# A change to a kernel

A Trainium2 kernel in raw Bass. Each change is traced through the code before it is run; then its result is given, and at the end why.

## The inputs

From the reference program:

~~~python
kernel_name = 'mk_conv_preact_d4_conv_nchw16_02b452'
~~~

The reference program's inputs, by name, type and shape:

~~~text
x: float32 [4, 16, 512, 512]
L0_conv_blk1_w1: float32 [1, 3, 5, 5]
L0_conv_blk1_b1: float32 [1]
L0_conv_blk1_w2: float32 [1, 3, 5, 5]
L0_conv_blk1_b2: float32 [1]
L0_conv_blk1_w3: float32 [1, 3, 5, 5]
L0_conv_blk1_b3: float32 [1]
L0_conv_blk1_a: float32 []
L0_conv_blk1_b: float32 []
L0_conv_blk1_c: float32 []
L0_conv_blk2_w1: float32 [1, 3, 5, 5]
L0_conv_blk2_b1: float32 [1]
L0_conv_blk2_w2: float32 [1, 3, 5, 5]
L0_conv_blk2_b2: float32 [1]
L0_conv_blk2_w3: float32 [1, 3, 5, 5]
L0_conv_blk2_b3: float32 [1]
L0_conv_blk2_a: float32 []
L0_conv_blk2_b: float32 []
L0_conv_blk2_c: float32 []
L1_conv_weight_int8: float32 [16, 16, 3, 3]
L1_conv_scale_weight: float32 [16]
L1_conv_bias: float32 [16]
L3_conv_w_real: float32 [16, 16, 3, 3]
L3_conv_w_imag: float32 [16, 16, 3, 3]
L3_conv_b_real: float32 [16]
L3_conv_b_imag: float32 [16]
~~~

## The kernel

This version passes the check below. Parts that the changes do not touch are left out, as marked.

~~~python
from contextlib import ExitStack
from dataclasses import dataclass
import numpy as np
import concourse.bass as bass
from concourse import mybir
F32 = mybir.dt.float32
F16 = mybir.dt.float16
ALU = mybir.AluOpType
ACT = mybir.ActivationFunctionType
AX = mybir.AxisListType
NB, NC, NH, NW = 4, 16, 512, 512
PAD = 8
PW = NW + 2 * PAD
RW = 2 * PW
YP = 2 * RW
# ... lines 16 to 21 left out
def split16(a):
    hi = a.astype(np.float16)
    return hi, (a - hi.astype(np.float64)).astype(np.float16)
def constants():
# ... lines 26 to 28 left out
    def slot(row, chan):
        place = row + (32, 4, 4, 4, 4, 4, 4, 8)[row // 4 + 2]
# ... lines 31 to 52 left out
    pt = np.zeros((128, 64), np.float32)
    th = 2 * np.pi / NW
    for p in range(128):
        r, ch = p // 16, p % 16
        rep[ch, p] = 1
        pt[p, r] = 1
# ... lines 59 to 63 left out
        pt[p, 27] = NH if r == 0 else 0
# ... lines 65 to 80 left out
    for pi in range(2):
        for k in range(2):
            win = 2 * (128 * k + np.arange(128)) + pi
# ... lines 84 to 97 left out
    hi, lo = split16(phi)
# ... lines 99 to 121 left out
        self.sem, self.n = sem, 0
# ... lines 123 to 126 left out
def dram(t, off, ap):
    return bass.AP(tensor=t.tensor, offset=t.offset + off, ap=ap)
# ... lines 129 to 133 left out
class Kernel:
    def __init__(self, nc, top, a, k, out):
        self.nc, self.top, self.a, self.k, self.out = nc, top, a, k, out
        self.x = a["x"]
        self.xs = nc.dram_tensor("xs", (NB, NC // 2 + 1, NH, 2, RW), F16).ap()
        self.ys = nc.dram_tensor("ys", (NB, NC // 2 + 1, NH, 2, RW), F16).ap()
        self.x1 = nc.dram_tensor("x1", (NB, 128, NC, 4, NW), F32).ap()
        self.x2 = nc.dram_tensor("x2", (NB, 128, NC, 4, NW), F32).ap()
        self.x3 = nc.dram_tensor("x3", (NB, 128, NC, 4, NW), F32).ap()
# ... lines 143 to 145 left out
        self.pt = sb(top, "pt", [128, 64], F32)
        self.cscale = sb(top, "cscale", [128, 2], F32)
        self.cbias = sb(top, "cbias", [128, 2], F32)
        self.wq = sb(top, "wq", [128, 2, 3, 128], F16)
        self.whq = sb(top, "whq", [128, 2, 2, 128], F16)
        self.swq = sb(top, "swq", [128, 2], F32)
        self.bf = sb(top, "bf", [128, NC], F32)
        self.gm = sb(top, "gm", [128, 6, 96], F32)
        self.vm = sb(top, "vm", [48, 2, 6, 48], F16)
        self.sv = sb(top, "sv", [128, 2], F32)
# ... lines 156 to 166 left out
    def sem(self, name):
        return self.top.enter_context(self.nc.semaphore(name))
# ... lines 169 to 171 left out
        self.sem = sem
# ... lines 173 to 175 left out
    def step(self, v, ins):
        self.tick(ins)
        v.wait_ge(self.sem, self.tick.n)
        return self.tick.n
def root(v, ch, s_root, n_root, ve, sq, r0, t, var, r, eps):
    at = ch.step(v, v.tensor_scalar(ve, var, eps, None, ALU.add))
# ... lines 182 to 188 left out
def root_step(s, ch_sem, at, s_root, ve, sq):
    s.wait_ge(ch_sem, at)
    s.activation(sq, ve, ACT.Sqrt).then_inc(s_root, 1)
def inverse(v, ch, s_root, n_root, tot, c2, col):
    at = ch.step(v, v.tensor_scalar(c2[:, 1:2], tot, 1e-30, None, ALU.max))
    v.wait_ge(s_root, n_root)
    ch.step(v, v.reciprocal(c2[:, 3:4], c2[:, 2:3]))
    ch.step(v, v.tensor_scalar(col[:, 0:1], c2[:, 3:4], WS, None, ALU.mult))
    ch.step(v, v.reciprocal(col[:, 1:2], col[:, 0:1]))
    return at
# ... lines 199 to 219 left out
def layer0(K):
    nc, a, k, top = K.nc, K.a, K.k, K.top
    sb, ps, sem = K.sb, K.ps, K.sem
    xs, ys, x, x1 = K.xs, K.ys, K.x, K.x1
    f_t, rstd, ones, pt = K.f_t, K.rstd, K.ones, K.pt
    cscale, cbias, wq, swq, gm, vm, sv, blhs = K.cscale, K.cbias, K.wq, K.swq, K.gm, K.vm, K.sv, K.blhs
    NU = NB * 16
    NG = 8 * NB
    with ExitStack() as ctx:
        xin = [sb(ctx, f"a_x{i}", [128, 2, 2048], F32) for i in range(2)]
# ... lines 230 to 233 left out
        ast = sb(ctx, "a_st", [128, 8, 6], F32)
        am = sb(ctx, "a_mv", [128, 1, 2], F32)
        amm = sb(ctx, "a_mr", [128, 2], F32)
        ap = ps(ctx, "a_p", [128, 512])
        rep = sb(ctx, "rep", [16, 128], F32)
        w16 = sb(ctx, "w16", [16, 3, 144], F32)
        rp = sb(ctx, "rp", [128, 3, 144], F32)
        qf = sb(ctx, "qf", [128, 3, 128], F32)
        ur = sb(ctx, "ur", [128, 6, 16, 3], F32)
        ui = sb(ctx, "ui", [128, 6, 16, 3], F32)
        vf = sb(ctx, "vf", [48, 6, 48], F32)
        c2b = sb(ctx, "c2b", [128, 16], F32)
        tfb = sb(ctx, "tfb", [128, 288], F32)
# ... lines 247 to 251 left out
        yt = [sb(ctx, f"c_y{i}", [128, 4, 2, PW], F16) for i in range(2)]
        st = sb(ctx, "c_st", [128, 8, 6], F32)
        win = [sb(ctx, "c_w0", [128, 16, RW], F16)]
# ... lines 255 to 268 left out
        win.append(sb(ctx, "c_w1", [128, 16, RW], F16))
        near = [sb(ctx, f"c_n{i}", [128, 4, PW], F16) for i in range(2)]
        twice = [sb(ctx, f"c_2{i}", [128, 4, PW], F16) for i in range(2)]
        pp = ps(ctx, "c_p", [128, 4, 512])
# ... lines 273 to 278 stand in the diff
        c_xd = [sem(f"c_xd{i}") for i in range(2)]
        c_1d = [sem(f"c_1d{i}") for i in range(2)]
        c_pe, c_act, c_hi, c_lo, c_pad, c_bn, c_mm, c_ag = (sem("c_" + n) for n in ("pe", "act", "hi", "lo", "pad", "bn", "mm", "ag"))
        w_c, w_f, w_t, w_sel, w_hi, w_wn = (sem("w_" + n) for n in ("c", "f", "t", "sel", "hi", "wn"))
        c_nh, c_nl, c_2a, c_2b, c_2c, c_z = (sem("c_" + n) for n in ("nh", "nl", "2a", "2b", "2c", "z"))
        w_td = [sem(f"w_td{i}") for i in range(2)]
        ch = Chain(a_v)
        mark = {}
        def place(u):
            blk, r = divmod(u, NU)
            b, q = divmod(r, 16)
# ... lines 290 to 298 stand in the diff
            blk, b, p, half = place(u)
# ... lines 300 to 313 stand in the diff
            rows_in(e, u, g)
            if n >= 2:
                e.wait_ge(c_pe, n - 1)
            return win[u % 2][:, 4 * g:4 * g + 4]
        def table_of(u):
            return u - 60 if 0 <= u - 60 < 64 else None
        def xwin(u):
# ... lines 321 to 329 stand in the diff
            if z is None:
                return p3[:, var, :, 0:288].rearrange("p h (c b d) -> p b d h c", b=2, d=9)[:, blk]
            return wc[0][:, blk, z, var].rearrange("p d (h c) -> p d h c", h=2)
        pads = [(slice(0, PAD), slice(2 * PAD, PAD, -1)), (slice(PAD + NW, PW), slice(PW - PAD - 2, PW - 2 * PAD - 2, -1))]
        d0 = f_t[0][:, 0:1]
        ve, sq, r0, t0 = (z[:, 0:1] for z in f_t[2:6])
# ... lines 336 to 347 stand in the diff
                    ch.step(v, v.tensor_tensor(d0, am[:, :, 0], amm[:, 0:1], ALU.subtract))
                    mark["d", i] = ch.step(v, v.scalar_tensor_tensor(d0, d0, d0, am[:, :, 1], ALU.mult, ALU.add))
                def v2(i):
                    v.wait_ge(a_p, 2 * i + 2)
                    ch.step(v, v.tensor_scalar(f_t[1][:, 0:1], ap[:, 1:2], 1.0 / 128, None, ALU.mult))
                    mark["rt", i] = root(v, ch, a_rt, i + 1, ve, sq, r0, t0, f_t[1][:, 0:1], rstd[:, 0:1], EPS5)
                    ch.step(v, v.tensor_scalar(amm[:, 1:2], rstd[:, 0:1], GS, None, ALU.mult))
# ... lines 355 to 365 stand in the diff
                        for to, fr, n in runs:
                            mark["we"] = ch.step(v, v.tensor_tensor(
                                we[:, :, d, to:to + n], wd[:, :, d, fr:fr + n], over(pv[0:15, :, d:d + 1], [[8, 2], [0, n]]), ALU.mult))
                def square():
# ... lines 370 to 373 left out
                    mark["sum"] = ch.step(v, v.tensor_reduce(c2[0:27, 0:2], sq_, AX.X, ALU.add))
# ... lines 375 to 389 left out
                def norms():
# ... lines 391 to 395 left out
                    ch.step(v, v.tensor_reduce(cbias[:, :], c6, AX.X, ALU.add))
                    for blk in range(2):
                        v.wait_ge(w_hi, 6)
                        for var in range(3):
                            mark["wc"] = ch.step(v, v.tensor_tensor(*(wide(blk, z, var) for z in (1, None, 0)), ALU.subtract))
                rr = rp[:, 1, :].rearrange("p (o y x) -> p y o x", y=3, x=3)
                rj = rp[:, 2, :].rearrange("p (o y x) -> p y o x", y=3, x=3)
                def tt(o, i0, i1, op):
                    return ch.step(v, v.tensor_tensor(o, i0, i1, op))
                def ts(o, i0, s, op=ALU.mult, s2=None, op2=None):
                    if op2 is None:
                        return ch.step(v, v.tensor_scalar(o, i0, s, s2, op))
                    return ch.step(v, v.tensor_scalar(o, i0, s, s2, op, op2))
                def six(u_r, u_i, outs):
                    ts(outs[0], u_r[:, :, 1], 1.0)
                    ts(outs[1], u_i[:, :, 1], -1.0)
                    tt(outs[2], u_r[:, :, 0], u_r[:, :, 2], ALU.add)
                    tt(outs[3], u_i[:, :, 0], u_i[:, :, 2], ALU.add)
# ... lines 414 to 457 stand in the diff
                    ts(neg, m2, -1.0)
                    ts(ur[q, 3], rr[q, 2], m1)
                    ch.step(v, v.scalar_tensor_tensor(ur[q, 3], rj[q, 2], neg, ur[q, 3], ALU.mult, ALU.add))
                    ts(ui[q, 3], rj[q, 2], m1)
                    ch.step(v, v.scalar_tensor_tensor(ui[q, 3], rr[q, 2], m2, ui[q, 3], ALU.mult, ALU.add))
                    ts(ur[q, 4], rr[q, 0], m0)
                    ts(ui[q, 4], rj[q, 0], m0)
                    ts(ur[q, 5], rj[q, 0], m0)
                    ts(ui[q, 5], rr[q, 0], m0, ALU.mult, -1.0, ALU.mult)
                    for t in range(3):
                        six(ur[q, 3 + t], ui[q, 3 + t], [vf[:, f, 16 * t:16 * t + 16] for f in range(6)])
                    ts(vf[:, :, :], vf[:, :, :], sv[q, 0:1])
                    ch.step(v, v.tensor_copy(vm[:, 0], vf[:, :, :]))
                    tt(vm[:, 1], vf[:, :, :], vm[:, 0], ALU.subtract)
                    ts(blhs[:, :], blhs[:, :], sv[0:2, 0:1], ALU.mult, GS, ALU.mult)
                    ts(sv[:, 1:2], sv[:, 1:2], 1.0 / GS)
                    v.wait_ge(w_c, 16)
                def table(ht, z):
                    w0 = 8 * ht + 4 * z
                    src = [gm[:, t, :].rearrange("p (f a o) -> p f a o", a=2, o=16)[:, :, 0] if z == 0 else
                           gm[:, t, 16:96].rearrange("p (f o) -> p f o", o=16) for t in range(3)]
                    m0, m1 = (mw[z][:, r].rearrange("p (f o) -> p f o", o=16) for r in range(2))
                    v.scalar_tensor_tensor(m0, src[1], chs[:, z, 0, ht:ht + 1], src[0], ALU.mult, ALU.add).then_inc(w_f, 1)
                    v.wait_ge(w_f, w0 + 1)
                    v.scalar_tensor_tensor(m1, src[2], chs[:, z, 1, ht:ht + 1], m0, ALU.mult, ALU.add).then_inc(w_f, 1)
# ... lines 483 to 487 left out
                    v.tensor_tensor(mwh[z][:, 1], mw[z][:, 1], mwh[z][:, 0], ALU.subtract).then_inc(w_f, 1)
                def low(u, g):
                    n = 4 * u + g
                    y, tl = yt[u % 2], tt_[n % 3]
                    hi, lo = y[:, g, 0, PAD:PAD + NW], y[:, g, 1, PAD:PAD + NW]
                    v.wait_ge(c_hi, n + 1)
                    v.scalar_tensor_tensor(lo, tl[:, :], YS, hi, ALU.mult, ALU.subtract).then_inc(c_lo, 1)
                def total(u, g):
                    blk, b, p, half = place(u)
# ... lines 497 to 500 left out
                    v.tensor_tensor(xw[:, g, :], tl[:, :], xw[:, g, :], ALU.add).then_inc(c_lo, 1)
# ... lines 502 to 504 left out
                    v.bn_stats(st[:, 4 * half + g, :], xw[:, g, :]).then_inc(c_bn, 1)
                def extremes(u, g):
                    c = 4 * (u - NU) + g
                    v.tensor_reduce(K.x1max[:, c:c + 1], xwin(u)[:, g, :], AX.X, ALU.max).then_inc(c_mm, 1)
                    v.tensor_reduce(K.x1min[:, c:c + 1], xwin(u)[:, g, :], AX.X, ALU.min).then_inc(c_mm, 1)
                def gather(u):
                    blk, b, p, half = place(u)
                    r = u - NU
                    if half == 1:
                        v.wait_ge(c_bn, 4 * (r + 1))
                        v.bn_aggr(K.mv1[:, r // 2, :], st[:, :, :].rearrange("p a b -> p (a b)")).then_inc(c_ag, 1)
                def copies(n):
                    w = four_rows(v, n)
                    v.tensor_copy(near[n % 2][0:96], w[0:96, :, 0:PW]).then_inc(c_nh, 1)
                    v.tensor_copy(near[n % 2][96:128], w[64:96, :, PW:RW]).then_inc(c_nl, 1)
                    if n < 4 * NU:
                        v.tensor_copy(twice[n % 2][0:64], w[0:64, :, PW:RW]).then_inc(c_2a, 1)
# ... lines 522 to 537 stand in the diff
                    for g in range(4):
                        if 4 * u + g + 1 < 8 * NU:
# ... lines 540 to 552 stand in the diff
                        if blk:
                            extremes(u, g)
# ... lines 555 to 557 left out
            def _(p):
                def p0(i):
                    p.wait_ge(a_v, mark["m", i])
                    p.matmul(ap[:, 0:1], ones[:, :], am[:, :, 0], start=True, stop=True).then_inc(a_p, 1)
                def p1_(i):
                    p.wait_ge(a_v, mark["d", i])
                    p.matmul(ap[:, 1:2], ones[:, :], d0, start=True, stop=True).then_inc(a_p, 1)
                def products(u, g):
                    blk, b, pr, half = place(u)
                    n = 4 * u + g
                    pg, buf, wu = pp[:, n % 4, :], win[half], wc[pr % 2]
# ... lines 569 to 573 left out
                    def four(weights, source, at, start=False, stop=False):
                        for j in range(4):
                            bk = 4 * g + j
                            var = 0 if (half, bk) == (0, 0) else (2 if (half, bk) == (1, 15) else 1)
                            t = p.matmul(pg[32 * j:32 * j + 32, :], weights[:, var], source[:, j, at:at + NW],
# ... lines 579 to 592 stand in the diff
                        p.wait_ge(w_wn, 12)
                    wnear = wn[pr % 2][:, blk]
                    p.wait_ge(c_nh, n + 1)
                    p.wait_ge(c_nl, n + 1)
                    for e, di in enumerate((2, 3, 5, 6)):
                        four(wnear[:, :, e], near[n % 2], PAD + DX[di])
                    p.wait_ge(*((c_2c, n - 4 * NU + 1) if blk else (c_2a, n + 1)))
                    p.wait_ge(c_2b, n + 1)
                    four(wnear[:, :, 4], twice[n % 2], PAD - 2)
                    t = four(wnear[:, :, 5], twice[n % 2], PAD - 1, stop=True)
                    t.then_inc(c_pe, 1)
                p0(0)
                p1_(0)
                p0(1)
                p1_(1)
                p.wait_ge(w_ld, 320)
                p.wait_ge(a_v, mark["we"])
# ... lines 610 to 612 left out
                p.wait_ge(a_v, mark["sum"])
                p.matmul(p1[:, 32:34], ones[0:27, :], c2[0:27, 0:2], start=True, stop=True).then_inc(w_p, 1)
                p.wait_ge(w_sel, 16)
                p.wait_ge(a_v, mark["cch"])
                for var in range(3):
                    for col in range(32):
                        t = p.matmul(p3[:, var, col // 16, 18 * (col % 16):18 * (col % 16) + 18], sel[:, var, col, :],
                                     cch[:, :], start=True, stop=True)
                t.then_inc(w_p, 1)
                p0(2)
                p1_(2)
                p.wait_ge(a_v, mark["wc"])
# ... lines 625 to 646 stand in the diff
                    s.wait_ge(c_pe, n + 1)
                    if n >= 3:
# ... lines 649 to 651 left out
                def high(u, g):
                    n = 4 * u + g
                    s.wait_ge(c_act, n + 1)
# ... lines 655 to 661 stand in the diff
                    s.activation(twice[n % 2][64:128, :, PAD - 2:PAD - 1 + NW], w[0:64, :, PW + PAD + 1:PW + PAD + 2 + NW], ACT.Copy).then_inc(c_2b, 1)
                    if n >= 4 * NU:
                        s.activation(twice[n % 2][0:64, :, PAD - 2:PAD - 1 + NW], w[0:64, :, PW + PAD - 2:PW + PAD - 1 + NW], ACT.Copy).then_inc(c_2c, 1)
                for blk in range(2):
                    pre = f"L0_conv_blk{blk + 1}_"
                    for d, nm in enumerate("abc"):
                        s.dma_start(wd[:, blk, d, :], a[f"{pre}w{d + 1}"].rearrange("a k y x -> (a k y) x")).then_inc(w_ld, 16)
                        s.dma_start(pv[:, blk, d:d + 1], dram(a[pre + nm], 0, [[0, 128], [1, 1]])).then_inc(w_ld, 16)
                        s.dma_start(pv[:, blk, 3 + d:4 + d], dram(a[f"{pre}b{d + 1}"], 0, [[0, 128], [1, 1]])).then_inc(w_ld, 16)
                s.dma_start(emb[:, :, :], k["emb"]).then_inc(w_ld, 16)
# ... lines 672 to 680 stand in the diff
                    for var in range(3):
                        s.activation(wide(blk, 0, var), wide(blk, None, var), ACT.Copy).then_inc(w_hi, 1)
                s.wait_ge(a_v, mark["wc"])
                copies(0)
# ... lines 685 to 710 stand in the diff
                    q.wait_ge(w_f, 8 * ht + 4 * z + 4)
                    if ht >= 2 and z == 0:
                        q.wait_ge(w_td[ht % 2], 16 * (ht // 2))
                    for l in range(2):
                        row = over(pt[:, 28:32], [[0, 3], [1, 4], [0, 16]])
                        if z == 0:
                            q.tensor_tensor(wx[:, l], over(mwh[0][:, l, :], [[16, 3], [0, 4], [1, 16]]), row, ALU.mult).then_inc(w_t, 1)
                            continue
                        q.tensor_tensor(wx[:, l], over(mwh[1][:, l, :], [[32, 3], [0, 4], [1, 16]]), row, ALU.mult).then_inc(w_t, 1)
                        q.tensor_tensor(mt[:, l], over(mwh[1][:, l, 16:80], [[16, 4], [0, 8], [1, 16]]),
                                        over(pt[:, 32:40], [[0, 4], [1, 8], [0, 16]]), ALU.mult).then_inc(w_t, 1)
                def near_weights(blk, to, done):
                    hi = wc[0][:, blk, 0]
                    for z, (rows, of, e, d) in enumerate(((slice(0, 96), slice(0, 96), 0, 2), (slice(0, 96), slice(0, 96), 2, 5),
                                                          (slice(96, 128), slice(64, 96), 0, 2), (slice(96, 128), slice(64, 96), 2, 5),
                                                          (slice(0, 64), slice(0, 64), 4, 2), (slice(64, 128), slice(0, 64), 4, 5))):
# ... lines 727 to 734 stand in the diff
                q.wait_ge(a_v, mark["wc"])
                q.memset(win[1][:, 15, :], 0.0).then_inc(c_z, 1)
# ... lines 737 to 744 stand in the diff
                            hv = yt[u % 2][:, g]
                            q.wait_ge(c_lo, 4 * u + g + 1)
                            for to, fr in pads:
                                q.tensor_copy(hv[:, :, to], hv[:, :, fr]).then_inc(c_pad, 1)
            @block.sync
            def _(e):
# ... lines 751 to 766 stand in the diff
                    if u >= 2:
                        e.wait_ge(c_pe, 4 * (u - 2) + g + 2)
                    elif u == 1 and g == 0:
                        e.wait_ge(a_v, mark["wc"])
                    if u < 2 and (first or last):
                        e.wait_ge(c_z, u + 1)
                    if blk:
# ... lines 774 to 802 stand in the diff
                    blk, b, p, half = place(u)
                    for m in range(2):
                        e.dma_start(dram(x1[b], (2 * p + m) * 4 * NW + (2 * half + g // 2) * NW + g % 2 * 64 * 4 * NC * NW,
                                         [[4 * NC * NW, 64], [1, NW]]), xwin(u)[m::2, g]).then_inc(c_1d[u % 2], 16)
# ... lines 807 to 811 left out
                e.dma_start(rep[:, :], k["rep"]).then_inc(w13_ld, 16)
                e.dma_start(pt[:, :], k["pt"]).then_inc(w13_ld, 16)
                e.dma_start(w16[:, 0, :].rearrange("i (o t) -> i o t", o=16), a["L1_conv_weight_int8"].rearrange("o i y x -> i o (y x)")).then_inc(w13_ld, 16)
                for j, nm in ((1, "L3_conv_w_real"), (2, "L3_conv_w_imag")):
                    e.dma_start(w16[:, j, :], a[nm].rearrange("i o y x -> i (o y x)")).then_inc(w13_ld, 16)
                for nm, j in (("L1_conv_scale_weight", 0), ("L1_conv_bias", 1)):
                    e.dma_start(swq[:, j:j + 1], dram(a[nm], 0, [[0, 8], [1, 16], [1, 1]])).then_inc(w13_ld, 16)
                e.dma_start(K.bf[:, :], dram(a["L1_conv_bias"], 0, [[0, 128], [1, 16]])).then_inc(w13_ld, 16)
                e.dma_start(chs[:, :, :, :], k["chs"]).then_inc(w_c, 16)
# ... lines 821 to 829 stand in the diff
                load_x(3)
                e.wait_ge(w_wn, 12)
                for q in range(2):
                    e.dma_start(wall[1][q:128:2, :], wall[0][1 - q:128:2, :]).then_inc(w_sw, 16)
                for u in range(2 * NU):
                    blk, b, p, half = place(u)
                    late = u < NU and u % 16 == 2 or u == 0
# ... lines 837 to 844 stand in the diff
                            load(u + 2, 0)
                            load(u + 2, 2)
# ... lines 847 to 854 left out
                        if n in loads_x:
                            load_x(loads_x[n][0], (loads_x[n][1],))
# ... lines 857 to 861 left out
def layer1(K, F):
    nc, k = K.nc, K.k
    sb, ps, sem = K.sb, K.ps, K.sem
    f_t, rstd, mean, ones, pt = K.f_t, K.rstd, K.mean, K.ones, K.pt
    swq, wq, whq, xin, d_io = K.swq, K.wq, K.whq, F.ring, F.io
# ... lines 867 to 869 left out
    with ExitStack() as ctx:
# ... lines 871 to 893 left out
        d_id, d_v, d_p, d_rt, d_n, d_r, d_q, d_h, d_pe, d_x, d_bn, d_ag = (
            sem("d_" + n) for n in ("idl", "v", "p", "rt", "n", "r", "q", "h", "pe", "x", "bn", "ag"))
        ch = Chain(d_v)
        mark = {}
        with nc.Block() as block:
            @block.vector
            def _(v):
                def close(n):
# ... lines 902 to 907 left out
                    v.scalar_tensor_tensor(xj, pp[:, 4 * (i % 2) + j, :], sm[:, 3:4], xj, ALU.mult, ALU.add).then_inc(d_x, 1)
# ... lines 909 to 912 left out
                def measure(n):
# ... lines 914 to 919 left out
                    v.bn_stats(s[:, 4 * g + j, :], xin[i % NXD][:, j, :]).then_inc(d_bn, 1)
                    if (g, j) == (15, 3):
                        v.wait_ge(d_bn, n + 1)
                        v.bn_aggr(mv[:, b, :], s[:, :, :].rearrange("p a b -> p (a b)")).then_inc(d_ag, 1)
# ... lines 924 to 932 left out
                ve, sq, r0, t = (z[:, 0:32] for z in f_t[2:6])
# ... lines 934 to 1027 left out
            def _(s):
                def scale_in(i):
# ... lines 1030 to 1033 left out
                    s.activation(tq[i % NR][:, :, :], xin[i % NXD][:, :, :], ACT.Identity, bias=qb[:, b:b + 1], scale=qr[:, b:b + 1]).then_inc(d_n, 1)
# ... lines 1035 to 1044 left out
                ve, sq = (z[:, 0:32] for z in f_t[2:4])
# ... lines 1046 to 1068 left out
            def _(e):
# ... lines 1070 to 1072 left out
                def load(i):
# ... lines 1074 to 1076 left out
                    e.dma_start(xin[i % NXD][:, :, :].rearrange("p a w -> p (a w)"), item(K.x1, i)).then_inc(d_io[i % NXD], 16)
                def load_plane(i):
# ... lines 1079 to 1081 left out
                    e.dma_start(xin[r % NXD][:, :, :].rearrange("p a w -> p (a w)"),
                                dram(K.x2[0], 4 * i * NW, [[4 * NC * NW, 128], [1, 4 * NW]])).then_inc(d_io[r % NXD], 16)
                def store(i):
                    e.wait_ge(d_x, 4 * (i + 1))
                    e.dma_start(item(K.x2, i), xin[i % NXD][:, :, :].rearrange("p a w -> p (a w)")).then_inc(d_io[i % NXD], 16)
# ... lines 1087 to 1133 left out
def layer2(K, F):
    nc, k = K.nc, K.k
    sb, ps, sem = K.sb, K.ps, K.sem
    f_t, rstd, mean = K.f_t, K.rstd, K.mean
    x2, x3 = K.x2, K.x3
    xin, e_io = F.ring, F.io
# ... lines 1140 to 1142 left out
    with ExitStack() as ctx:
# ... lines 1144 to 1149 left out
        v0 = [sb(ctx, f"e_v0{i}", [128, NW], F32) for i in range(2)]
# ... lines 1151 to 1160 left out
        ch = Chain(e_v)
        mark = {}
        def cols(j):
            return max(0, 128 * j - 8), min(512, 128 * j + 136)
        with nc.Block() as block:
            @block.vector
            def _(v):
# ... lines 1168 to 1191 left out
                v3, v2 = nb[:, :].rearrange("p (b c) -> p b c", c=NC), nb[:, :].rearrange("p (t c) -> p t c", c=2)
# ... lines 1193 to 1214 left out
                ve, sq, r0, t = (z[:, 0:32] for z in f_t[2:6])
# ... lines 1216 to 1368 left out
def layer3(K, F):
    nc, k, out = K.nc, K.k, K.out
    sb, ps, sem = K.sb, K.ps, K.sem
    f_t, rstd, mean, pt = K.f_t, K.rstd, K.mean, K.pt
    gm, vm, sv, blhs, x3 = K.gm, K.vm, K.sv, K.blhs, K.x3
    cs, ci, hil, phi, id16, bmov = F.cs, F.ci, F.hil, F.phi, F.id16, F.bmov
    NXF, LAG = 20, 6
    NI = NB + 64 * NB
    passes = ((0, 0), (1, 0), (0, 1))
    with ExitStack() as ctx:
        fm = sb(ctx, "f_m", [128, 2, 4], F32)
        fr = sb(ctx, "f_r", [128, 2, 4], F32)
        one = sb(ctx, "f_one", [128, 1], F32)
        xin = [sb(ctx, f"f_x{i}", [128, NW], F32) for i in range(NXF)]
# ... lines 1383 to 1388 left out
        wq = [w[:, 384:768].rearrange("p (l f n) -> p l f n", l=2, f=3) for w in wt]
# ... lines 1390 to 1398 left out
        P = ps(ctx, "f_P", [128, 4, 512])
# ... lines 1400 to 1406 left out
        ch = Chain(f_v)
        mark = {}
# ... lines 1409 to 1412 left out
        def place(i):
            s_, b = divmod(i, NB)
            return hl[s_ % 3][:, :, b], qh[s_ % 3][:, :, b]
# ... lines 1416 to 1423 left out
        with nc.Block() as block:
            @block.vector
            def _(v):
# ... lines 1427 to 1434 left out
                def wave(i, j):
                    n, row = item(i)[2], i >= NB
                    cc_, k_ = ci if row else cs, kk[i // NB % 2][:, i % NB]
                    src, dst, off, op = ((P[0:n, 1], t1[i % 3], 0, ALU.subtract), (P[0:n, 2 + i % 2], t2[i % 2], 4, ALU.add))[j]
# ... lines 1439 to 1489 left out
            def _(p):
# ... lines 1491 to 1535 left out
                def half(i, f, bank, l, wl, of_q, start, stop):
# ... lines 1537 to 1746 left out
def build(nc, a, k, out):
    with ExitStack() as top:
        K = Kernel(nc, top, a, k, out)
        layer0(K)
        F = Tables(
# ... lines 1752 to 1783 left out
~~~

## The check

Each version is built for the chip and then run in the instruction-level simulator with its race detector on. The run must end, and the outputs must be finite and agree with the reference within bounds. A version can fail by a data race, a semaphore race, a deadlock, NaN or inf, wrong values, a read of memory that it has not written, or a refusal by the build. The simulator fills memory that was never written with NaN and refuses most reads of bytes that still belong to an earlier tile.

## Change 1, to the kernel above

~~~diff
--- before.py
+++ after.py
@@ -273,6 +273,7 @@
         pq = ap[:, 16:512]
         w_ld, w_p, w_rt, w13_ld, w13_p, w13_rt, a_v = (sem(n) for n in ("w0_ld", "w0_p", "w0_rt", "w13_ld", "w13_p", "w13_rt", "a_v"))
         a_ld = [sem(f"a_ld{i}") for i in range(2)]
+        a_s1 = [sem(f"a_s1{i}") for i in range(2)]
         a_sd, a_bn, a_p, a_rt, a_g, a_hi, a_lo, a_pad, w_sw = (sem("a_" + n) for n in ("sd", "bn", "p", "rt", "g", "hi", "lo", "pad", "sw"))
         c_ld = [[sem(f"c_ld{i}{j}") for j in range(2)] for i in range(2)]
         c_yd = [sem(f"c_yd{i}") for i in range(2)]
@@ -290,9 +291,10 @@
             return blk, b, q // 2, q % 2
         def first_group(i):
             image, j = divmod(i - 3, 8)
-            return 64 * image + 4 + 7 * j + 2 * (i == 3) if i > 2 else -2
-        steps = {first_group(i) + z: (i, z) for i in range(2, NG) for z in range(4) if first_group(i) + z >= 0}
-        loads_x = {first_group(i - 2) + 4 + 2 * c: (i, c) for i in range(4, NG) for c in range(2)}
+            return 64 * image + 2 + 7 * j + (i == 3) if i > 2 else -3
+        steps = {first_group(i) + z: (i, z) for i in range(2, NG) for z in range(6) if first_group(i) + z >= 0}
+        parts_at = [15 + 7 * (z // 2) + 3 * (z % 2) for z in range(10)]
+        loads_x = {first_group(i - 2) + 6 + 2 * c: (i, c) for i in range(4, NG) for c in range(2)}
         def stage_of(n):
             return steps.get(n, (None, None))
         def rows(t, u, m, row, chan):
@@ -300,14 +302,20 @@
             return dram(t, b * NC * NH * NW + (2 * p + m) * chan + 256 * half * row, [[row, 64], [64 * row, 4], [1, NW]])
         def pair(b, g, row, slot=0):
             return ((b * 9 + g) * NH + row) * YP + slot * RW
-        def n_xs(i):
-            return 16 * sum(2 + (r % 8 in (0, 7)) for r in range(i))
+        def inputs_stored(e, i):
+            e.wait_ge(a_sd, 32 * (i - (i > 1)))
+            if i > 1:
+                e.wait_ge(a_s1[0], 16)
+                e.wait_ge(a_s1[1], 16)
         def stored(e, u):
-            e.wait_ge(c_yd[u % 2], 16 * sum(8 + 4 * (place(r)[2] in (0, 7)) for r in range(u % 2, u, 2)))
+            e.wait_ge(c_yd[u % 2], 128 * (u // 2))
+        def sources(p):
+            outer = {0: [(0, (0,), 1, 0), (0, (1,), 0, 1)], 7: [(8, (0,), 8, 0), (8, (1,), 7, 1)]}
+            return outer.get(p, []) + [(p + 1, (0, 1), p + 1, 0)] * (p < 7)
         def at_edge(half, g):
             return (half, g // 2) in ((0, 0), (1, 1))
         def rows_in(e, u, g):
-            n = sum(1 + (place(r)[2] == 0) for r in range(u % 2, u + 1, 2))
+            n = sum(len(sources(place(r)[2])) for r in range(u % 2, u + 1, 2))
             e.wait_ge(c_ld[u % 2][g // 2], 16 * (3 + at_edge(u % 2, g)) * n)
         def four_rows(e, n):
             u, g = divmod(n, 4)
@@ -321,9 +329,7 @@
             return xin[u % 2][:, 0, :].rearrange("p (g w) -> p g w", w=NW)
         def views(i):
             xr = xin[i % 2][:, :, :].rearrange("p c (r w) -> p c r w", w=NW)
-            if i == 1:
-                return [(xr[:, c], yt[c][:, :, 0, PAD:PAD + NW], yt[c][:, :, 1, PAD:PAD + NW]) for c in range(2)]
-            return [(xr, *(h[:, :, l, PAD:PAD + NW].rearrange("p (c r) w -> p c r w", c=2) for l in range(2)))]
+            return [(xr[:, c], t[:, :, 0, PAD:PAD + NW], t[:, :, 1, PAD:PAD + NW]) for c, t in enumerate(halves_of(i))]
         def halves_of(i):
             return yt if i == 1 else [h[:, 4 * c:4 * c + 4] for c in range(2)]
         def wide(blk, z, var):
@@ -336,12 +342,13 @@
         with nc.Block() as block:
             @block.vector
             def _(v):
-                def v0(i):
-                    v.wait_ge(a_ld[i % 2], 128 * (i // 2 + 1))
-                    for j in range(8):
-                        v.bn_stats(ast[:, j, :], xin[i % 2][:, j // 4, 512 * (j % 4):512 * (j % 4) + 512]).then_inc(a_bn, 1)
-                    v.wait_ge(a_bn, 8 * (i + 1))
-                    mark["m", i] = ch.step(v, v.bn_aggr(am[:, 0, :], ast[:, :, :].rearrange("p a b -> p (a b)")))
+                def v0(i, c):
+                    v.wait_ge(a_ld[i % 2], 32 * (i // 2 + 1))
+                    for j in range(4):
+                        v.bn_stats(ast[:, 4 * c + j, :], xin[i % 2][:, c, 512 * j:512 * j + 512]).then_inc(a_bn, 1)
+                    if c:
+                        v.wait_ge(a_bn, 8 * (i + 1))
+                        mark["m", i] = ch.step(v, v.bn_aggr(am[:, 0, :], ast[:, :, :].rearrange("p a b -> p (a b)")))
                 def v1(i):
                     v.wait_ge(a_p, 2 * i + 1)
                     ch.step(v, v.tensor_scalar(amm[:, 0:1], ap[:, 0:1], 1.0 / 128, None, ALU.mult))
@@ -355,11 +362,10 @@
                     xv = xin[i % 2][:, :, :].rearrange("p c n -> p (c n)")
                     v.tensor_scalar(xv, xv, amm[:, 0:1], amm[:, 1:2], ALU.subtract, ALU.mult).then_inc(a_g, 1)
                     v.wait_ge(a_g, i + 1)
-                def v3(i):
-                    v.wait_ge(a_hi, i + 1)
-                    for xr, hi, lo in views(i):
-                        t = v.tensor_tensor(lo, xr, hi, ALU.subtract)
-                    t.then_inc(a_lo, 1)
+                def v3(i, c):
+                    v.wait_ge(a_hi, 2 * i + c + 1)
+                    xr, hi, lo = views(i)[c]
+                    v.tensor_tensor(lo, xr, hi, ALU.subtract).then_inc(a_lo, 1)
                 def taps():
                     v.wait_ge(w_ld, 320)
                     for d, runs in enumerate([[(2, 0, 5)], [(1, 0, 2), (4, 2, 1), (6, 3, 2)], [(0, 0, 2), (4, 2, 1), (7, 3, 2)]]):
@@ -414,44 +420,53 @@
                     ts(outs[3], outs[3], -1.0)
                     tt(outs[4], u_i[:, :, 0], u_i[:, :, 2], ALU.subtract)
                     tt(outs[5], u_r[:, :, 0], u_r[:, :, 2], ALU.subtract)
-                def channel_weights():
-                    v.wait_ge(w13_ld, 160)
-                    v.wait_ge(w13_p, 1)
-                    ch.step(v, v.tensor_copy(rp[:, :, :].rearrange("p j n -> p (j n)"), pq[:, 0:432]))
-                    ch.step(v, v.memset(qf[:, :, :], 0.0))
+                def channel_weights(part):
                     rq = rp[:, 0, :].rearrange("p (o y x) -> p y x o", y=3, x=3)
-                    for ro in range(8):
-                        for ky in range(3):
-                            ri = ro + ky - 1
-                            if 0 <= ri < 8:
-                                dst = qf[:, :, 16 * ro:16 * ro + 16]
-                                ch.step(v, v.scalar_tensor_tensor(dst, rq[:, ky], pt[:, ri:ri + 1], dst, ALU.mult, ALU.add))
-                    ch.step(v, v.tensor_copy(wq[:, 0], qf[:, :, :]))
-                    ch.step(v, v.tensor_tensor(wq[:, 1], qf[:, :, :], wq[:, 0], ALU.subtract))
-                    ch.step(v, v.memset(qf[:, :, :], 0.0))
-                    for s_, to, ky in ((0, 0, 0), (1, 112, 2)):
-                        q0, q2 = qf[:, 0, to:to + 16], qf[:, 1, to:to + 16]
-                        ts(q0, rq[:, ky, 0], pt[:, 40 + s_:41 + s_])
-                        ch.step(v, v.scalar_tensor_tensor(q0, rq[:, ky, 1], pt[:, 42 + s_:43 + s_], q0, ALU.mult, ALU.add))
-                        ts(q2, rq[:, ky, 2], pt[:, 40 + s_:41 + s_])
-                    ch.step(v, v.tensor_copy(K.whq[:, 0], qf[:, 0:2]))
-                    ch.step(v, v.tensor_tensor(K.whq[:, 1], qf[:, 0:2], K.whq[:, 0], ALU.subtract))
-                    ts(ur[:, 0], rr[:, 1], 1.0)
-                    tt(ur[:, 1], rr[:, 0], rr[:, 2], ALU.add)
-                    tt(ur[:, 2], rj[:, 0], rj[:, 2], ALU.subtract)
-                    ts(ui[:, 0], rj[:, 1], 1.0)
-                    tt(ui[:, 1], rj[:, 0], rj[:, 2], ALU.add)
-                    tt(ui[:, 2], rr[:, 2], rr[:, 0], ALU.subtract)
-                    for t in range(3):
+                    if part == 0:
+                        v.wait_ge(w13_ld, 160)
+                        v.wait_ge(w13_p, 1)
+                        ch.step(v, v.tensor_copy(rp[:, :, :].rearrange("p j n -> p (j n)"), pq[:, 0:432]))
+                        ch.step(v, v.memset(qf[:, :, :], 0.0))
+                    if part < 4:
+                        for ro in (2 * part, 2 * part + 1):
+                            for ky in range(3):
+                                ri = ro + ky - 1
+                                if 0 <= ri < 8:
+                                    dst = qf[:, :, 16 * ro:16 * ro + 16]
+                                    ch.step(v, v.scalar_tensor_tensor(dst, rq[:, ky], pt[:, ri:ri + 1], dst, ALU.mult, ALU.add))
+                    if part == 4:
+                        ch.step(v, v.tensor_copy(wq[:, 0], qf[:, :, :]))
+                        ch.step(v, v.tensor_tensor(wq[:, 1], qf[:, :, :], wq[:, 0], ALU.subtract))
+                        ch.step(v, v.memset(qf[:, :, :], 0.0))
+                    if part == 5:
+                        for s_, to, ky in ((0, 0, 0), (1, 112, 2)):
+                            q0, q2 = qf[:, 0, to:to + 16], qf[:, 1, to:to + 16]
+                            ts(q0, rq[:, ky, 0], pt[:, 40 + s_:41 + s_])
+                            ch.step(v, v.scalar_tensor_tensor(q0, rq[:, ky, 1], pt[:, 42 + s_:43 + s_], q0, ALU.mult, ALU.add))
+                            ts(q2, rq[:, ky, 2], pt[:, 40 + s_:41 + s_])
+                        ch.step(v, v.tensor_copy(K.whq[:, 0], qf[:, 0:2]))
+                        ch.step(v, v.tensor_tensor(K.whq[:, 1], qf[:, 0:2], K.whq[:, 0], ALU.subtract))
+                    if part == 6:
+                        ts(ur[:, 0], rr[:, 1], 1.0)
+                        tt(ur[:, 1], rr[:, 0], rr[:, 2], ALU.add)
+                        tt(ur[:, 2], rj[:, 0], rj[:, 2], ALU.subtract)
+                        ts(ui[:, 0], rj[:, 1], 1.0)
+                        tt(ui[:, 1], rj[:, 0], rj[:, 2], ALU.add)
+                        tt(ui[:, 2], rr[:, 2], rr[:, 0], ALU.subtract)
+                    if part > 6:
+                        t = part - 7
                         six(ur[:, t], ui[:, t], [gm[:, t, 16 * f:16 * f + 16] for f in range(6)])
-                    g3 = gm[:, 0:3, :].rearrange("p t n -> p (t n)")
-                    tt(tfb[:, :], g3, g3, ALU.mult)
-                    mark["g3"] = ch.step(v, v.tensor_reduce(c2b[:, 0:1], tfb[:, :], AX.X, ALU.add))
-                def scaled_weights():
-                    g3 = gm[:, 0:3, :].rearrange("p t n -> p (t n)")
-                    v.wait_ge(w13_p, 2)
-                    mark["sv"] = inverse(v, ch, w13_rt, 1, pq[:, 0:1], c2b, sv)
-                    ts(g3, g3, sv[:, 0:1])
+                    if part == 9:
+                        g3 = gm[:, 0:3, :].rearrange("p t n -> p (t n)")
+                        tt(tfb[:, :], g3, g3, ALU.mult)
+                        mark["g3"] = ch.step(v, v.tensor_reduce(c2b[:, 0:1], tfb[:, :], AX.X, ALU.add))
+                def scaled_weights(part):
+                    if part == 0:
+                        g3 = gm[:, 0:3, :].rearrange("p t n -> p (t n)")
+                        v.wait_ge(w13_p, 2)
+                        mark["sv"] = inverse(v, ch, w13_rt, 1, pq[:, 0:1], c2b, sv)
+                        ts(g3, g3, sv[:, 0:1])
+                        return
                     q = slice(0, 48)
                     m0, m1, m2 = (pt[q, r:r + 1] for r in range(3))
                     neg = c2b[q, 8:9]
@@ -522,16 +537,16 @@
                 ch.step(v, v.memset(ones[:, :], 1.0))
                 ch.step(v, v.memset(we[:, :, :, :], 0.0))
                 mark["blhs"] = ch.step(v, v.memset(blhs[:, :], 0.0))
-                v0(0), v1(0), v2(0)
-                v0(1), v1(1)
-                v3(0)
+                v0(0, 0), v0(0, 1), v1(0), v2(0)
+                v0(1, 0), v0(1, 1), v1(1)
+                v3(0, 0), v3(0, 1)
                 v2(1)
                 taps()
                 square()
-                v3(1)
+                v3(1, 0), v3(1, 1)
                 pieces()
                 norms()
-                v0(2), v1(2)
+                v0(2, 0), v0(2, 1), v1(2)
                 copies(0)
                 for u in range(2 * NU):
                     blk, b, p, half = place(u)
@@ -540,13 +555,18 @@
                             copies(4 * u + g + 1)
                         i, s = stage_of(4 * u + g)
                         if i is not None:
-                            (v0, v1, v2, v3)[s](i)
-                        if (u, g) == (3, 2):
+                            if s < 2:
+                                v0(i, s)
+                            elif s < 4:
+                                (v1, v2)[s - 2](i)
+                            else:
+                                v3(i, s - 4)
+                        if 4 * u + g == 14:
                             mark["v"] = ch.n
-                        if (u, g) == (3, 3):
-                            channel_weights()
-                        if (u, g) == (5, 2):
-                            scaled_weights()
+                        if 4 * u + g in parts_at:
+                            channel_weights(parts_at.index(4 * u + g))
+                        if 4 * u + g in (50, 57):
+                            scaled_weights((4 * u + g) // 57)
                         if table_of(u) is not None and g % 2 == 0:
                             table(table_of(u), g // 2)
                         (total if blk else low)(u, g)
@@ -579,14 +599,14 @@
                                          start=start, stop=stop, tile_position=(0, 32 * j))
                         return t
                     rows4 = buf[:, 4 * g:4 * g + 4]
+                    i, s = stage_of(n)
                     for di in (4, 0, 1, 7, 8):
+                        if s == 3 and di == 1:
+                            p1_(i)
                         for wl, xl in ((0, 0), (0, 1), (1, 0)):
                             four(wu[:, blk, wl, :, di], rows4, xl * PW + PAD + DX[di], start=(di, wl, xl) == (4, 0, 0))
-                    i, s = stage_of(n - 1)
-                    if s == 0:
+                    if s == 2:
                         p0(i)
-                    if s == 1:
-                        p1_(i)
                     for di in (2, 3, 5, 6):
                         four(wu[:, blk, 1, :, di], rows4, PAD + DX[di])
                     if n == 0:
@@ -625,22 +645,21 @@
                 for u in range(2 * NU):
                     for g in range(4):
                         products(u, g)
-                        if (u, g) == (3, 2):
+                        if 4 * u + g == 14:
                             p.wait_ge(w13_ld, 160)
                             p.wait_ge(a_v, mark["v"])
                             p.matmul(pq[:, 0:432], rep[:, :], w16[:, :, :].rearrange("p j n -> p (j n)"), start=True, stop=True).then_inc(w13_p, 1)
-                        if (u, g) == (4, 1):
+                        if 4 * u + g == 48:
                             p.wait_ge(a_v, mark["g3"])
                             p.matmul(pq[:, 0:1], ones[:, :], c2b[:, 0:1], start=True, stop=True).then_inc(w13_p, 1)
             @block.scalar
             def _(s):
-                def hi(i):
-                    s.wait_ge(a_g, i + 1)
-                    if i > 1:
-                        s.wait_ge(a_sd, n_xs(i))
-                    for xr, hi_, lo_ in views(i):
-                        t = s.activation(hi_, xr, ACT.Copy)
-                    t.then_inc(a_hi, 1)
+                def hi(i, c):
+                    if c == 0:
+                        s.wait_ge(a_g, i + 1)
+                        if i > 1:
+                            s.wait_ge(a_sd, 32 * (i - 1))
+                    s.activation(views(i)[c][1], views(i)[c][0], ACT.Copy).then_inc(a_hi, 1)
                 def evict(u, g):
                     blk, b, _, half = place(u)
                     n = 4 * u + g
@@ -655,7 +674,7 @@
                     if u >= 2 and g == 0:
                         stored(s, u)
                     elif g == 0:
-                        s.wait_ge(a_sd, n_xs(2))
+                        inputs_stored(s, 2)
                     s.activation(yt[u % 2][:, g, 0, PAD:PAD + NW], tt_[n % 3][:, :], ACT.Copy, scale=YS).then_inc(c_hi, 1)
                 def copies(n):
                     w = four_rows(s, n)
@@ -672,9 +691,9 @@
                 s.dma_start(tri[:, :], k["tri"]).then_inc(w_ld, 16)
                 s.dma_start(sel[:, :, :, :], k["sel"]).then_inc(w_sel, 16)
                 root_step(s, a_v, mark["rt", 0], a_rt, ve, sq)
-                hi(0)
+                hi(0, 0), hi(0, 1)
                 root_step(s, a_v, mark["rt", 1], a_rt, ve, sq)
-                hi(1)
+                hi(1, 0), hi(1, 1)
                 root_step(s, a_v, mark["w"], w_rt, c2[:, 2:4], c2[:, 4:6])
                 s.wait_ge(w_p, 3)
                 for blk in range(2):
@@ -685,26 +704,24 @@
                 for u in range(2 * NU):
                     for g in range(4):
                         i, st_ = stage_of(4 * u + g)
+                        if st_ == 3:
+                            root_step(s, a_v, mark["rt", i], a_rt, ve, sq)
                         if 4 * u + g + 1 < 8 * NU:
                             copies(4 * u + g + 1)
-                        if st_ == 2:
-                            root_step(s, a_v, mark["rt", i], a_rt, ve, sq)
-                        if (u, g) == (5, 2):
+                        if 4 * u + g == 50:
                             root_step(s, a_v, mark["sv"], w13_rt, c2b[:, 1:2], c2b[:, 2:3])
                         evict(u, g)
                         if u < NU:
                             high(u, g)
-                        if st_ == 2:
-                            hi(i)
+                        if st_ in (3, 4):
+                            hi(i, st_ - 3)
             @block.gpsimd
             def _(q):
-                def mirror(i):
-                    q.wait_ge(a_lo, i + 1)
-                    for t in yt if i == 1 else [h]:
-                        hv = t[:, :, :, :].rearrange("p r l w -> p (r l) w")
-                        for to, fr in pads:
-                            t = q.tensor_copy(hv[:, :, to], hv[:, :, fr])
-                    t.then_inc(a_pad, 1)
+                def mirror(i, c):
+                    q.wait_ge(a_lo, 2 * i + c + 1)
+                    hv = halves_of(i)[c][:, :, :, :].rearrange("p r l w -> p (r l) w")
+                    q.tensor_copy(hv[:, :, pads[0][0]], hv[:, :, pads[0][1]])
+                    q.tensor_copy(hv[:, :, pads[1][0]], hv[:, :, pads[1][1]]).then_inc(a_pad, 1)
                 def table(ht, z):
                     wx = wt[ht % 2][:, 384 * z:384 * z + 384].rearrange("p (l f r o) -> p l f r o", l=2, f=3, o=16)
                     mt = wt[ht % 2][:, 768:1792].rearrange("p (l f r o) -> p l f r o", l=2, f=4, o=16)
@@ -727,8 +744,8 @@
                         q.tensor_copy(to[rows, :, e:e + 2], hi[of, :, d:d + 2]).then_inc(w_wn, 1)
                         q.wait_ge(w_wn, done + z + 1)
                 q.memset(win[0][:, 0, :], 0.0).then_inc(c_z, 1)
-                mirror(0)
-                mirror(1)
+                mirror(0, 0), mirror(0, 1)
+                mirror(1, 0), mirror(1, 1)
                 q.wait_ge(w_hi, 6)
                 near_weights(0, wn[0][:, 0], 0)
                 near_weights(1, wn[0][:, 1], 6)
@@ -737,8 +754,8 @@
                 for u in range(2 * NU):
                     for g in range(4):
                         i, s = stage_of(4 * u + g)
-                        if s == 3:
-                            mirror(i)
+                        if s in (4, 5):
+                            mirror(i, s - 4)
                         if table_of(u) is not None and g % 2 == 0:
                             table(table_of(u), g // 2)
                         if u < NU:
@@ -751,16 +768,14 @@
                 def load_x(i, channels=(0, 1)):
                     b, g = divmod(i, 8)
                     if i >= 2:
-                        e.wait_ge(a_lo, i - 1)
-                    for c, r in ((c, r) for c in channels for r in range(4)):
-                        e.dma_start(xin[i % 2][:, c, NW * r:NW * r + NW],
-                                    dram(x, ((b * NC + 2 * g + c) * NH + 16 * r) * NW, [[NW, 16], [64 * NW, 8], [1, NW]])).then_inc(a_ld[i % 2], 16)
-                def store_xs(i):
+                        e.wait_ge(a_lo, 2 * (i - 1))
+                    for c in channels:
+                        e.dma_start(xin[i % 2][:, c, :], dram(x, (b * NC + 2 * g + c) * NH * NW, [[4 * NW, 128], [1, 4 * NW]])).then_inc(a_ld[i % 2], 16)
+                def store_xs(i, c):
                     b, g = divmod(i, 8)
-                    e.wait_ge(a_pad, i + 1)
-                    for c, gp, slot in [(0, g, 1), (1, g + 1, 0)] + [(1, 0, 0)] * (g == 0) + [(0, 8, 1)] * (g == 7):
-                        e.dma_start(dram(xs, pair(b, gp, 0, slot), [[YP, 16], [64 * YP, 8], [16 * YP, 4], [1, RW]]),
-                                    halves_of(i)[c][:, :, :, :].rearrange("p r l w -> p r (l w)")).then_inc(a_sd, 16)
+                    e.wait_ge(a_pad, 2 * i + c + 1)
+                    e.dma_start(dram(xs, pair(b, g + c, 0, 1 - c), [[4 * YP, 128], [YP, 4], [1, RW]]),
+                                halves_of(i)[c][:, :, :, :].rearrange("p r l w -> p r (l w)")).then_inc(a_s1[c] if i == 1 else a_sd, 16)
                 def load(u, g):
                     blk, b, p, half = place(u)
                     src, first, last = ys if blk else xs, (half, g) == (0, 0), (half, g) == (1, 2)
@@ -774,29 +789,33 @@
                         r = 16 * b + 2 * min(7, p + 1) + 2
                         stored(e, r)
                         stored(e, r + 1)
+                    elif u < 2:
+                        e.wait_ge(a_sd, 32)
+                        e.wait_ge(a_s1[0], 16)
                     else:
-                        e.wait_ge(a_sd, n_xs(8 * b + min(7, p + 1) + 1))
+                        inputs_stored(e, 8 * b + min(7, p + 1) + 1)
                     f, n = int(first), 8 - first - last
                     parts = [(0, 48, -4, f, n), (96, 8, -8, f, 8 - f), (112, 8, 20, 0, 8 - last)]
                     parts += [(16, 40, 0, 0, 1)] * first + [(0, 40, -4, 7, 1)] * last
-                    for gp in (0, 1) if p == 0 else (p + 1,):
+                    for gp, slots, of, slot in sources(p):
                         for to, count, row, j, banks in parts:
-                            e.dma_start(win[half][to + gp % 2:to + 2 * count:2, 4 * g + j:4 * g + j + banks],
-                                        dram(src, pair(b, gp, 256 * half + 64 * g + 16 * j + row), [[RW, count], [16 * YP, banks], [1, RW]])).then_inc(c_ld[half][g // 2], 16)
+                            at = dram(src, pair(b, of, 256 * half + 64 * g + 16 * j + row, slot), [[(3 - len(slots)) * RW, count * len(slots) // 2], [16 * YP, banks], [1, RW]])
+                            first_p = to + gp % 2 + 2 * slots[0]
+                            e.dma_start(win[half][first_p:to + 2 * count:6 - 2 * len(slots), 4 * g + j:4 * g + j + banks], at).then_inc(c_ld[half][g // 2], 16)
                 def load_res(u):
                     r = u - NU
                     if r >= 2:
                         e.wait_ge(c_mm, 8 * (r - 1))
                         e.wait_ge(c_1d[u % 2], 128 * (r // 2))
                     else:
-                        e.wait_ge(a_lo, NG - 1 + u % 2)
+                        e.wait_ge(a_lo, 2 * (NG - 1 + u % 2))
                     for m in range(2):
                         e.dma_start(xwin(u)[m::2], rows(x, u, m, NW, NH * NW)).then_inc(c_xd[u % 2], 16)
                 def store_y(u, g):
                     blk, b, p, half = place(u)
                     e.wait_ge(c_pad, 8 * u + 2 * g + 2)
                     y = yt[u % 2][:, g].rearrange("p l w -> p (l w)")
-                    for m, gp, slot in [(0, p, 1), (1, p + 1, 0)] + [(1, 0, 0)] * (p == 0) + [(0, 8, 1)] * (p == 7):
+                    for m, gp, slot in ((0, p, 1), (1, p + 1, 0)):
                         e.dma_start(dram(ys, pair(b, gp, 256 * half + 64 * g, slot), [[YP, 64], [1, RW]]), y[m::2]).then_inc(c_yd[u % 2], 16)
                 def store_x1(u, g):
                     e.wait_ge(c_lo, 4 * u + g + 1)
@@ -821,9 +840,11 @@
                 e.wait_ge(a_v, mark["blhs"])
                 for j, nm in enumerate(("L3_conv_b_real", "L3_conv_b_imag")):
                     e.dma_start(blhs[j:j + 1, 0:16], a[nm].rearrange("(p n) -> p n", p=1)).then_inc(w13_ld, 16)
-                store_xs(0)
+                store_xs(0, 0)
+                store_xs(0, 1)
+                store_xs(1, 0)
                 load_x(2)
-                store_xs(1)
+                store_xs(1, 1)
                 for u in range(2):
                     for g in (0, 2):
                         load(u, g)
@@ -837,8 +858,8 @@
                     for g in range(4):
                         n = 4 * u + g
                         i, s = stage_of(n)
-                        if s == 3:
-                            store_xs(i)
+                        if s in (4, 5):
+                            store_xs(i, s - 4)
                         if u + 2 < 2 * NU and not late and g % 2:
                             load(u + 2, g - 1)
                         if u + 2 < 2 * NU and late and g == 3:
~~~

### Trace

1. The diff in order.
 - New semaphores `a_s1[0..1]`.
 - `first_group`, `steps` (six stages instead of four), `parts_at` and `loads_x` get new group numbers.
 - `n_xs` becomes `inputs_stored`. `stored` counts 128 per pair of units. `sources` is added and `rows_in` counts with it.
 - `views` gives two halves of `h` or `yt`.
 - `v0` and `v3` split by channel (`a_ld`, `a_bn`, `a_hi`, `a_lo`).
 - `channel_weights` and `scaled_weights` split into parts (`rp`, `qf`, `wq`, `whq`, `ur`, `ui`, `gm`, `pq`).
 - The vector prologue and loop dispatch follow the six stages.
 - PE: `p0` and `p1_` in `products` move from `stage_of(n - 1)` with s 0/1 to `stage_of(n)` with s 2/3; the two `pq` matmuls move to n = 14 and 48.
 - Scalar: `hi(i, c)`, `root_step` at stage 3. Pool: `mirror(i, c)`.
 - Sync: `load_x` with 4-row partitions, `store_xs(i, c)`, `load` over `sources`, `load_res`, `store_y` without duplicates.

2. Input layout. `load_x` gives partition p rows 4p..4p+3 (`[[4 * NW, 128], [1, 4 * NW]]`), two DMAs of 16 each. `v0(i, c)` waits `32 * (i // 2 + 1)`: 32 for i = 0 and 1, 64 for i = 2. `store_xs` writes `[[4 * YP, 128], [YP, 4], [1, RW]]` from `[128, 4, RW]`, so row 4p+r lands at row 4p+r. Both ends agree.

3. Can a reload of `xin` overtake a reader? `load_x(i)` waits `a_lo >= 2 * (i - 1)`. For i = 2 that is 2, the value after `v3(0, 1)`, and each `v3` itself waits for `hi` through `a_hi >= 2 * i + c + 1`. The last readers are behind the wait.

4. Edge groups in `load`. Old stores duplicated channel 1 into group 0 slot 0 and channel 14 into group 8 slot 1. `sources(0)` reads group 0 slot 0 from pair 1 slot 0 (channel 1) and slot 1 from pair 0 slot 1 (channel 0). `sources(7)` reads channel 15 from pair 8 slot 0 and channel 14 from pair 7 slot 1. With one slot, the partition step is 6-2 = 4 and the source step 2*RW, count//2 entries. For count 48 and slot 1, the slice length is ceil(94/4) = 24; for 8 it is ceil(14/4) = 4; for 40 it is ceil(78/4) = 20. The shapes match, and the two slots hit disjoint partitions.

5. Count of `c_ld`: p = 0 has 3 sources, p = 1..6 one, p = 7 two; `rows_in` sums the same `len(sources(...))` times 3 or 4 parts. `load` issues exactly that many.

6. Are the stored inputs complete for `load`? For u < 2 the needed channels are 0, 1 and 2: `store_xs(0, 0)`, `(0, 1)` (a_sd = 32) and `(1, 0)` (a_s1[0] = 16). At u = 2, `inputs_stored(e, 3)` asks a_sd >= 64 and both `a_s1` at 16, which covers inputs 0, 1, 2. `hi(2, 0)` waits a_sd >= 32, so `h` is free; `hi(3, 0)` waits 64. The scalar's first write of `yt` waits `inputs_stored(s, 2)`, covering both stores of input 1.

7. The stage table by hand. `first_group(2)` = -3, so `steps` keeps 0:(2,3), 1:(2,4), 2:(2,5). `first_group(3)` = 2+0+1 = 3, giving 3..8 for i = 3 with `v1(3)` at n = 5 and `v2(3)` at 6. i = 4 takes 9..14. No key is overwritten. The vector prologue runs `v0(2, 0), v0(2, 1), v1(2)`, and the loop at n = 0 runs `v2(2)`. On the vector side each stage happens once.

8. The same table on PE. Unchanged prologue lines run `p0(2)` and `p1_(2)` before the wait on `mark["wc"]`. In the old code `products` used `stage_of(n - 1)` with s 0 and 1; for i = 2 those groups were negative and dropped. Now `products(0, 0)` takes `i, s = stage_of(n)` with n = 0, which is (2, 3). The loop over `(4, 0, 1, 7, 8)` reaches di = 1 and `if s == 3 and di == 1: p1_(i)` holds, so `p1_(2)` is issued a second time.

9. Effect on memory. The second `p1_(2)` waits only on `a_v >= mark["d", 2]`, set in `v1(2)`, then writes `ap[:, 1:2]` with `start=True`. On the vector engine, `v2(2)` at n = 0 waits `a_p >= 6`. PE increments: two each for inputs 0, 1, 2, so the prologue already gives 6. `v2(2)` may therefore read `ap[:, 1:2]` while the second matmul writes it. Does PE wait for `v2(2)` anywhere before di = 1? The printed waits there are `mark["d", 2]` and `mark["wc"]`, both earlier ticks than `v2(2)`. Lines 569 to 573 of `products` are left out; they precede an n = 0 product, and the printed vector order puts only `copies(1)` between `v1(2)`/`copies(0)` and `v2(2)`. Nothing printed orders the pair. The Trainium skill's page on PSUM says TensorE writing and VectorE reading one bank and quadrant at once is a `PSUM_COLLISION`, and that guards belong per bank.

10. Effect on the count. `a_p` is 7 after `products(0, 0)`. At n = 5, `v1(3)` waits `a_p >= 2 * 3 + 1` = 7, which the extra increment meets. It reads `ap[:, 0:1]` before `p0(3)`, issued in `products` at n = 5 after the first five taps and gated by `mark["m", 3]`. So the read and the write of `ap[:, 0:1]` are unordered too, and the value would be input 2's. Every later input is off by one: `v2(3)` waits 8, which `p0(3)` alone meets, while `p1_(3)` comes later. All increments come from PE in order, so this is a data fault and not two sources racing on one semaphore.

11. Could it stall first? An extra increment only makes `>=` waits easier; `p1_(2)`'s own wait is already met. No stall arises.

12. Remaining places. `parts_at` = 15, 18, 22, 25, 29, 32, 36, 39, 43, 46. The `rep` matmul is at PE n = 14 and part 0 at vector n = 15. `mark["g3"]` is set at 46, PE uses it at 48, and `scaled_weights(0)` and the root step sit at 50. Here `ap` and `pq` share a bank, but near 14 and 48 the scheduled `p0`/`p1_` fall at 11, 12, 18 and 46, 53, so they do not add a nearer fault. `store_y` gives 2 DMAs × 4 groups × 16 = 128 per unit, matching `128 * (u // 2)`.

13. Weighing. The layout, edge sources and store counts hold. The repeated `p1_(2)` does not: it leaves a PE write of `ap[:, 1:2]` unordered against the read in `v2(2)`, and then lets `v1(3)` read `ap[:, 0:1]` with no order against `p0(3)`. Wrong statistics would follow, but the race detector should meet the unordered PSUM accesses first. The forecast is a data race on `ap`.

Verdict before the run: it fails with a data race (chance of passing: 4 in 100).

### Result

The version failed with a data race.

~~~text
PsumBankConflict: PSUM bank conflict (core 0): PE WRITE(a_p) and the earlier DVE READ(a_p) both use PSUM bank 0, partitions 0-31, and nothing orders them: the earlier instruction is DVE instruction #101 and engine PE is only synchronized with DVE instructions through #94.
Prior Instruction I-247 : DVE TensorScalarPtr wait:S[a_p]>=6 out=[dt.float32@f_t1_set:[[64, 128], [1, 1]]] in=[dt.float32@a_p_set+1:[[512, 128], [1, 1]], 0.0078125] op0=AluOpType.mult reverse0=False op1=AluOpType.bypass reverse1=False apply_transpose=False is_tensor_scalar_addr=False is_scalar_tensor_tensor=False is_tensor_tensor_scan=False negate_second_output=False  update:S[a_v]++1
Current Instruction I-7428 :  PE Matmult wait:S[a_v]>=64 out=[dt.float32@a_p_set+1:[[512, 128], [1, 1]]] in=[dt.float32@f_t0_set:[[64, 128], [1, 1]], dt.float32@ones_set:[[128, 128], [1, 128]]] start_tensor_calc=True stop_tensor_calc=True tile_size=(128, 128) tile_position=(0, 0)  update:S[a_p]++1
~~~

## Trying a fix

Steps 8 and 9 found it: the message's PE Matmult, gated by `a_v>=64`, is the second `p1_(2)`; DVE #101 is the `v2(2)` read gated by `a_p>=6`. One issue must go; dropping the prologue's keeps `p1_` and `v2` on the same stage.

~~~diff
--- before.py
+++ after.py
@@ -641,5 +641,4 @@
                 t.then_inc(w_p, 1)
                 p0(2)
-                p1_(2)
                 p.wait_ge(a_v, mark["wc"])
                 for u in range(2 * NU):
~~~

With one `p1_(2)`, `a_p` is 5 after the prologue and 6 inside `products(0, 0)`, so `v2(2)` reads after the write and `v1(3)` again needs `p0(3)`. The new wait of `v2(2)` on the first product needs `copies(0)` and the loads, all issued earlier, so no cycle is seen. At n = 48 the `pq` matmul follows `v2(9)` through `root_step` and `copies(48)`. A later fault hidden by this one remains the main risk. Chance of passing: 82 in 100.

The patched version passed the check.

The run confirms the cure: one `p1_` per input restores order and count (no run on a chip). The shift of stages stays; only the early issue of `p1_(2)` is given up. In the forecast, "needs `copies(0)`" is false: `p.wait_ge(c_nh, n + 1)` stands after the loop that issues `p1_(2)`. That it needs the loads rests on left-out lines 569 to 573, so it is likely only.

## Why change 1 failed

The Trainium skill's PSUM page decides it: two engines on one bank and quadrant need an order, whichever columns they touch, and a chip can raise `PSUM_COLLISION`. Before the change, stages 0 and 1 of input 2 fell on groups -2 and -1, which `first_group(i) + z >= 0` dropped, so only the prologue issued its matmuls.

The trace in hindsight. Step 8 decided it, by finding `p1_(2)` issued twice. Step 9 named the very pair in the message, and the message confirms that the left-out lines 569 to 573 add no order against that read.

Step 12 is false in its list "11, 12, 18 and 46, 53", which leaves out three places. Input 5 runs over groups 16 to 21, so its `p1_` is at 19. Input 9 runs over 44 to 49, so its `p1_` is at 47, one group before the `pq` matmul at 48. Input 10 starts at 51, so its `p1_` is at 54. Step 1 is also false where it says that both `pq` matmuls move: `(u, g) == (3, 2)` already was n = 14, and only the second one moves, from n = 17 to 48. The patched version keeps that schedule, and the simulator accepted it. Step 6 is false where it puts the wait `inputs_stored(s, 2)` before the scalar's first write of `yt`: `hi(1, 0)` and `hi(1, 1)` write `yt` earlier, and the wait stands before the first write in `high`.

The second fault, in step 10, follows from the code (not run). The patched version does not have it, since `a_p` is 6 after `products(0, 0)` there.

To carry over. When a staged schedule is shifted so that a loop takes over a stage the prologue used to issue, list by hand, for the first inputs, every issue on each engine, and compare the increments with the waits on the other engine.
